# A change to a kernel

A Trainium2 kernel in raw Bass for eight cores. Each change is traced through the code before it is run; then its result is given, and at the end why.

## The inputs

From the reference program:

~~~python
kernel_name = 'mk_decoder_preln_d2_seqx_r8_25a1ff'
~~~

The reference program's inputs, by name, type and shape, before any split over the cores:

~~~text
x: float32 [16, 256, 128]
ctx_1024: float32 [16, 64, 128]
itok_BxSx64_0_2047: int32 [16, 256, 64]
mask_Bx1xSxS2_fk1: float32 [16, 1, 256, 64]
L0_attn_Wkv: float32 [128, 2048]
L0_attn_bkv: float32 [2048]
L0_attn_Wq: float32 [128, 1024]
L0_attn_bq: float32 [1024]
L0_attn_Wp: float32 [1024, 128]
L0_attn_bp: float32 [128]
L0_xattn_W_q: float32 [128, 128]
L0_xattn_W_kv_down: float32 [128, 128]
L0_xattn_W_kv_up: float32 [256, 128]
L0_xattn_W_out: float32 [128, 128]
L0_ffn_ln_scale: float32 [128]
L0_ffn_ln_bias: float32 [128]
L0_ffn_gate_w: float32 [8, 128]
L0_ffn_Wg: float32 [8, 128, 256]
L0_ffn_Wu: float32 [8, 128, 256]
L0_ffn_Wd: float32 [8, 256, 128]
L0_ffn_sWg: float32 [128, 256]
L0_ffn_sWu: float32 [128, 256]
L0_ffn_sWd: float32 [256, 128]
L1_attn_f_in_w: float32 [644, 128]
L1_attn_f_conv_w: float32 [384, 4]
L1_attn_f_conv_b: float32 [384]
L1_attn_f_dt_bias: float32 [4]
L1_attn_f_A_log: float32 [4]
L1_attn_f_Dp: float32 [4]
L1_attn_f_norm_w: float32 [256]
L1_attn_f_out_w: float32 [128, 256]
L1_attn_b_in_w: float32 [644, 128]
L1_attn_b_conv_w: float32 [384, 4]
L1_attn_b_conv_b: float32 [384]
L1_attn_b_dt_bias: float32 [4]
L1_attn_b_A_log: float32 [4]
L1_attn_b_Dp: float32 [4]
L1_attn_b_norm_w: float32 [256]
L1_attn_b_out_w: float32 [128, 256]
L1_xattn_W_q: float32 [128, 1024]
L1_xattn_W_k: float32 [128, 1024]
L1_xattn_W_v: float32 [128, 1024]
L1_xattn_W_o: float32 [1024, 128]
L1_ffn_gate_w: float32 [128, 8]
L1_ffn_gate_b: float32 [8]
L1_ffn_expert_w: float32 [8, 128, 128]
L1_ffn_expert_b: float32 [8, 128]
~~~

## The kernel

This version passes the check below. Parts that the changes do not touch are left out, as marked.

~~~python
from contextlib import ExitStack
import concourse.bass as bass
from concourse import mybir
F32 = mybir.dt.float32
F32R = mybir.dt.float32r
I32 = mybir.dt.int32
BF16 = mybir.dt.bfloat16
ALU = mybir.AluOpType
ACT = mybir.ActivationFunctionType
AX = mybir.AxisListType.X
LN_EXP = "natural_log_exp_and_others"
NCORES = 8
P = 128
BALL, S, D = 16, 256, 128
B = BALL // NCORES
U = S // P
NT = B * U
TOK = NT * P
K = 64
# ... lines 20 to 23 left out
    def sb(self, name, shape, dt=F32):
        return self.stack.enter_context(self.nc.sbuf_tensor(f"{self.prefix}_{name}", shape, dt))
    def ps(self, name, shape, dt=F32):
        return self.stack.enter_context(self.nc.psum_tensor(f"{self.prefix}_{name}", shape, dt))
    def sem(self, name):
        self.sems.append(self.nc.alloc_semaphore(f"{self.prefix}_{name}"))
        return self.sems[-1]
def bcast(ap, n, where):
    return ap.unsqueeze(where).to_broadcast(list(ap.shape[:where]) + [n] + list(ap.shape[where:]))
def product(pe, out, lhsT, rhs):
    for n, (a, b) in enumerate(((0, 1), (1, 0), (0, 0))):
        mm = pe.matmul(out, lhsT(a), rhs(b), start=(n == 0), stop=(n == 2))
# ... lines 36 to 40 left out
class Norm:
# ... lines 42 to 52 left out
    def count(self, dve, x, t):
        dve.bn_stats(self.stats[:, t, :], x).then_inc(self.sems.counted, 1)
# ... lines 55 to 60 left out
    def invert(self, act):
# ... lines 62 to 64 left out
        act.activation(self.rstd[:, :], self.ln[:, :], ACT.Exp, scale=-0.5).then_inc(self.sems.inverted, 1)
# ... lines 66 to 69 left out
class Weights:
# ... lines 71 to 76 left out
    def start(self, sp, group):
        for name in self.groups[group]:
            every = tuple(slice(None) for _ in self.dram[name].shape)
# ... lines 80 to 82 left out
def row_counter(m, w, bias):
    NEVER = -1e30
    PACK, BITS = 3, 7
    GROUPS = -(-K // PACK)
# ... lines 87 to 97 left out
    count = m.sb("count", [P, NT, GROUPS, PACK])
    log = wrap[:, :].rearrange("p (t k) -> p t k", k=K)
    step, counted, logged = m.sem("index_step"), m.sem("rows_counted"), m.sem("logged")
    named = count[:, :, :, :].rearrange("p t g r -> p t (g r)")[:, :, 0:K]
    def count_rows(dve):
# ... lines 103 to 133 left out
    def unpack(dve):
# ... lines 135 to 143 left out
        dve.tensor_copy(count[:, :, :, :].rearrange("p t g r -> p r g t"), digits[:, :, :, :]).then_inc(step, 1)
        dve.wait_ge(step, base + 5)
        dve.tensor_scalar(log, named, 1.0, None, ALU.max).then_inc(counted, 1)
        dve.tensor_scalar(bias[:, :, :], named, 0.0, NEVER, ALU.is_equal, ALU.mult).then_inc(counted, 1)
    def take_logs(act):
        act.wait_ge(counted, 1)
        act.activation(log, log, ACT.Ln).then_inc(logged, 1)
    def finish_bias(dve):
        dve.wait_ge(logged, 1)
        dve.wait_ge(counted, 2)
        dve.tensor_tensor(bias[:, :, :], bias[:, :, :], log, ALU.add).then_inc(counted, 1)
        dve.wait_ge(counted, 3)
    return count_rows, unpack, take_logs, finish_bias
def self_attention(nc, block, stack, x, ident, w, sems, own_norm, all_norm, next_norm, bias):
    H, HD = 16, 64
    HP = H // 2
    Q = B * H
    PP = P // BALL
    NALL = S // PP
    NCH = len(all_norm)
    CT = NALL // NCH
    HT = NALL // U
    NTURN = NALL // 4
# ... lines 167 to 193 stand in the diff
    own_ready, own_turned, own_high, own_low = (m.sem(n) for n in ("own_ready", "own_turned", "own_high", "own_low"))
    a_mm, a_high, a_low, qbias_mm, qbias_ready = (m.sem(n) for n in ("a_mm", "a_high", "a_low", "qbias_mm", "qbias_ready"))
    crow_mm, crow_ready, q_mm, q_ready, m_mm, m_ready = (m.sem(n) for n in ("crow_mm", "crow_ready", "q_mm", "q_ready", "m_mm", "m_ready"))
    xn_ready, xn_pool, xn_turned, xallT_ready, zeroed = (m.sem(n) for n in ("xn_ready", "xn_pool", "xn_turned", "xallT_ready", "zeroed"))
    scored, soft, exp_ready, probsT_ready = (m.sem(n) for n in ("scored", "soft", "exp_ready", "probsT_ready"))
# ... lines 199 to 213 stand in the diff
        w.start(sp, "sa_bq")
        sp.dma_start(wqT[:, :, :], w.dram["sa_wqT"]).then_inc(qk_loaded, 16)
        sp.dma_start(wkT[:, :, :], w.dram["sa_wkT"]).then_inc(qk_loaded, 16)
        for n in range(NCH):
            sp.dma_start(xall[:, CT * n : CT * n + CT, :], w.dram["x_all"][:, CT * n : CT * n + CT, :]).then_inc(all_loaded[n], 16)
        for name in w.groups:
            if name not in ("own", "sa_bq"):
                w.start(sp, name)
    @block.gpsimd
    def _(pool):
        pool.memset(one[:, :], 1.0).then_inc(zeroed, 1)
        pool.memset(spread[:, :, :, :, :], 0.0).then_inc(zeroed, 1)
# ... lines 226 to 234 stand in the diff
        pe.wait_ge(own_ready, NT)
        for t in range(NT):
            mm = pe.transpose(ps_s[1][:, P * t : P * t + P], xn[:, t, :], ident[:, :])
        mm.then_inc(own_turned, 1)
        w.wait(pe, "sa_bq")
        bq = w["sa_bq"]
        pe.wait_ge(qk_loaded, 32)
        for n, h in enumerate(heads):
            r, c = HD * (h % 2), h // 2
            bank, at = place(h)
            mm = pe.matmul(ps_o[:, bank, P * at : P * at + P], wqT[r : r + HD, c, :], wkT[r : r + HD, c, :], start=True, stop=True)
            if n % 4 == 3:
                mm.then_inc(a_mm, 1)
        for c in range(HP):
            mm = pe.matmul(ps_x[0][:, 2 * c : 2 * c + 2], wkT[:, c, :], bq[:, c, :], start=True, stop=True)
        mm.then_inc(qbias_mm, 1)
        def turn(j):
            n, last = 4 * j // CT, (4 * j + 3) % CT
            pe.wait_ge(xn_ready, OWN_TILES * n + min(OWN_TILES, last + 1))
            if last >= OWN_TILES:
                pe.wait_ge(xn_pool, (CT - OWN_TILES) * n + last + 1 - OWN_TILES)
            if j >= 2:
                pe.wait_ge(xallT_ready, j - 1)
            else:
                pe.wait_ge(qbias_ready, 1)
            for g in range(4):
                mm = pe.transpose(ps_x[j % 2][:, P * g : P * g + P], xall[:, 4 * j + g, :], ident[:, :])
            mm.then_inc(xn_turned, 1)
        def queries(n):
            bank, at = place(heads[n])
            pe.wait_ge(a_low, bank + 1)
            if n >= 2:
                pe.wait_ge(q_ready, n - 1)
            product(pe, ps_s[n % 2][:, :], lambda half: ah[:, half, bank, at, :], lambda half: xnT[:, half, :]).then_inc(q_mm, 1)
        pe.wait_ge(own_low, 1)
# ... lines 270 to 325 stand in the diff
        own_norm.invert(act)
        act.wait_ge(own_turned, 1)
        act.activation(xnT[:, 0, :], ps_s[1][:, :], ACT.Copy).then_inc(own_high, 1)
        for n in range(4):
            act.wait_ge(a_mm, n + 1)
            act.activation(ah[:, 0, n, :, :], ps_o[:, n, :].rearrange("p (c d) -> p c d", d=D), ACT.Copy).then_inc(a_high, 1)
        act.wait_ge(qbias_mm, 1)
        act.activation(qbias[:, :], ps_x[0][:, 0:H], ACT.Copy).then_inc(qbias_ready, 1)
        act.wait_ge(qbias_ready, 1)
        all_norm[0].invert(act)
# ... lines 336 to 365 stand in the diff
        w.wait(dve, "own")
        for t in range(NT):
            own_norm.count(dve, x[:, t, :], t)
        own_norm.finish(dve)
        own_norm.ready(dve)
        for t in range(NT):
            own_norm.tile(dve, xn[:, t, :], x[:, t, :], t).then_inc(own_ready, 1)
        def statistics(n):
            dve.wait_ge(all_loaded[n], 16)
            for g in range(CT):
                all_norm[n].count(dve, xall[:, CT * n + g, :], g)
            all_norm[n].finish(dve)
        def apply(n):
            all_norm[n].ready(dve)
            normalise(dve, n, range(OWN_TILES), xn_ready)
        def split_a(n):
            dve.wait_ge(a_high, n + 1)
            dve.tensor_tensor(ah[:, 1, n, :, :], ps_o[:, n, :].rearrange("p (c d) -> p c d", d=D), ah[:, 0, n, :, :],
                              ALU.subtract).then_inc(a_low, 1)
        dve.wait_ge(own_high, 1)
        dve.tensor_tensor(xnT[:, 1, :], ps_s[1][:, :], xnT[:, 0, :], ALU.subtract).then_inc(own_low, 1)
        statistics(0)
        split_a(0)
        apply(0)
        statistics(1)
        split_a(1)
        split_a(2)
        apply(1)
        statistics(2)
        split_a(3)
        apply(2)
# ... lines 397 to 403 stand in the diff
                dve.wait_ge(soft, 6 * u)
            dve.tensor_reduce(rowmax[:, :], logits, AX, ALU.max).then_inc(soft, 1)
            dve.wait_ge(soft, 6 * u + 1)
            dve.tensor_tensor(shifted[:, :, :], logits, bcast(rowmax[:, :], BALL, 2), ALU.subtract).then_inc(soft, 1)
            dve.wait_ge(exp_ready, u + 1)
            dve.tensor_reduce(rowsum[:, :], probs[:, :, :], AX, ALU.add).then_inc(soft, 1)
            dve.wait_ge(soft, 6 * u + 3)
            dve.reciprocal(rinv[:, :], rowsum[:, :]).then_inc(soft, 1)
            dve.wait_ge(soft, 6 * u + 4)
            dve.wait_ge(zeroed, 2)
            if u:
                dve.wait_ge(probsT_ready, u)
            for e in range(2):
                pick = lambda ap: ap.rearrange("p (i e) t -> p i e t", e=2)[:, :, e, :]
# ... lines 418 to 437 stand in the diff
        _, self.experts, f = w.dram["ge_wg"].shape
        self.halves = [keep.sb(f"{n}_halves", [D, 2, self.experts, f], F32R) for n in ("wg", "wu")]
        self.w = w
        self.lnb_rows = keep.sb("ln_bias_rows", [D, P])
        self.gateS = keep.sb("gate_scaled", [D, 8])
        self.gbias = keep.sb("gate_bias", [P, 8])
        self.parts = [(n, slice(e, e + 3)) for e in range(0, self.experts, 3) for n in range(2)]
    def begin(self, m):
        self.high, self.low = m.sem("w_high"), m.sem("w_low")
        self.gate_prep, self.gbias_mm, self.gbias_ready = m.sem("gate_prep"), m.sem("gbias_mm"), m.sem("gbias_ready")
    def scale_gate(self, dve):
        self.w.wait(dve, "ge")
        dve.tensor_copy(self.lnb_rows[:, :], bcast(self.w["ge_bias"][:, 0], P, 1)).then_inc(self.gate_prep, 1)
        dve.tensor_scalar(self.gateS[:, :], self.w["ge_gateT"][:, :], self.w["ge_scale"][:, 0:1], None, ALU.mult).then_inc(self.gate_prep, 1)
    def gate_bias(self, pe, bank):
        pe.wait_ge(self.gate_prep, 2)
        pe.matmul(bank[:, 0:8], self.lnb_rows[:, :], self.w["ge_gateT"][:, :], start=True, stop=True).then_inc(self.gbias_mm, 1)
    def copy_gate_bias(self, dve, bank):
        dve.wait_ge(self.gbias_mm, 1)
        dve.tensor_copy(self.gbias[:, :], bank[:, 0:8]).then_inc(self.gbias_ready, 1)
    def copy_high(self, act, i):
        n, some = self.parts[i]
        act.activation(self.halves[n][:, 0, some, :], self.raw[n][:, some, :], ACT.Copy).then_inc(self.high, 1)
    def subtract(self, pool, i):
        n, some = self.parts[i]
        pool.wait_ge(self.high, i + 1)
        pool.tensor_tensor(self.halves[n][:, 1, some, :], self.raw[n][:, some, :], self.halves[n][:, 0, some, :], ALU.subtract).then_inc(self.low, 1)
class CrossContext:
    H, HD = 16, 64
    HP = H // 2
    SCALE = 1.0 / HD**0.5
    def __init__(self, keep, w):
        self.w = w
        self.keyed = keep.sb("keyed", [D, B, self.H, K])
        self.valued = keep.sb("valued", [P, B, self.HP, D])
        self.mask = keep.sb("mask_scaled", [P, NT, K])
    def begin(self, m):
        self.blocks = {n: m.sb(f"{n}_blocks", [P, B, self.HP, 2, K]) for n in ("key", "value")}
        self.banks = [m.ps(f"ps_w{n}", [P, 512]) for n in range(2)]
        self.zeroed, self.project_mm, self.block_ready = m.sem("zeroed"), m.sem("kv_mm"), m.sem("kv_ready")
        self.masked = m.sem("masked")
        self.fold_mm, self.folded = m.sem("fold_mm"), m.sem("folded")
    def zero(self, pool):
        for blocks in self.blocks.values():
            pool.memset(blocks[:, :, :, :, :], 0.0).then_inc(self.zeroed, 1)
# ... lines 483 to 485 left out
    def project(self, pe, which):
        if which == "value":
            pe.wait_ge(self.block_ready, 4)
        else:
            self.w.wait(pe, "xa")
        weight = self.w["xa_wk" if which == "key" else "xa_wv"]
        for c in range(self.HP):
            mm = pe.matmul(self.banks[c // 4][:, P * (c % 4) : P * (c % 4) + P], weight[:, P * c : P * c + P], self.w["ctxT"][:, :],
                           start=True, stop=True)
            if c % 4 == 3:
                mm.then_inc(self.project_mm, 1)
    def copy_blocks(self, act, which, half):
        act.wait_ge(self.zeroed, 2)
        act.wait_ge(self.project_mm, (2 if which == "value" else 0) + half + 1)
        for e in range(2):
            rows = slice(K * e, K * e + K)
            src = self.banks[half][rows, :].rearrange("p (c b k) -> p c b k", c=4, b=B)
            act.activation(self.blocks[which][rows, :, 4 * half : 4 * half + 4, e, :].rearrange("p b c k -> p c b k"), src,
                           ACT.Copy).then_inc(self.block_ready, 1)
    def fold(self, pe, j):
# ... lines 506 to 508 left out
        bank = self.banks[j % 2]
        if j < 4:
            for i in range(2):
                c = 2 * j + i
                mm = pe.matmul(bank[:, 256 * i : 256 * i + 256], self.w["xa_wqT"][:, c, :], self.blocks["key"][:, :, c, :, :], start=True, stop=True)
        else:
            b, half = (j - 4) // 2, (j - 4) % 2
            for i in range(4):
                c = 4 * half + i
                mm = pe.matmul(bank[:, D * i : D * i + D], self.blocks["value"][:, b, c, :, :].rearrange("p e k -> p (e k)"), self.w["xa_wo"][:, c, :],
                               start=True, stop=True)
        mm.then_inc(self.fold_mm, 1)
    def copy_folded(self, act, j):
        act.wait_ge(self.fold_mm, j + 1)
        bank = self.banks[j % 2]
        if j < 4:
            op = act.activation(self.keyed[:, :, 4 * j : 4 * j + 4, :].rearrange("p b (c e) k -> p c b (e k)", c=2),
                                bank[:, :].rearrange("p (c b k) -> p c b k", c=2, b=B), ACT.Copy, scale=self.SCALE)
        else:
            b, half = (j - 4) // 2, (j - 4) % 2
            op = act.activation(self.valued[:, b, 4 * half : 4 * half + 4, :], bank[:, :].rearrange("p (c d) -> p c d", d=D), ACT.Copy)
        op.then_inc(self.folded, 1)
def gathered_attention(nc, block, stack, x, ident, w, sems, norm, next_norm, bias, halves, cross):
    H, HD = 16, 8
    HP, VW = H // 2, 2 * (HD + 1)
    SCALE = 1.0 / HD**0.5
    HK = H * K
# ... lines 536 to 538 left out
    keys = m.sb("keys", [P, B, H, K])
    vals = m.sb("vals", [P, B, HP, VW])
    xn = m.sb("xn", [P, B, U, D])
    xnT = m.sb("xnT", [P, B, U * P])
    qT = m.sb("qT", [P, B, U * P])
    logits = m.sb("logits", [P, 2, H, K])
    rowmax = m.sb("rowmax", [P, 2, H])
    shifted = m.sb("shifted", [P, 2, H, K])
    probs = m.sb("probs", [P, 2, HK])
    probsT = m.sb("probsT", [P, 2, HP, P])
    rinv = m.sb("rinv", [P, 2, HP, 2])
    o = m.sb("o", [P, U, D])
    oT = m.sb("oT", [P, U, P])
    ps_s = m.ps("ps_s", [P, H, K])
    ps_p = m.ps("ps_p", [P, HP, P])
    ps_m = m.ps("ps_m", [P, 512])
    ps_o = m.ps("ps_o", [P, 512])
    halves.begin(m)
    cross.begin(m)
    ps_v = ps_s[:, 8:12, :].rearrange("p (b e) k -> p b (e k)", b=B)
    ps_q = [ps_m[:, 0 : U * P], ps_o[:, 0 : U * P]]
    ctx_mm, ctx_ready, key_mm, key_ready = (m.sem(n) for n in ("ctx_mm", "ctx_ready", "key_mm", "key_ready"))
    val_mm, val_ready, keys_ready, ones_ready = (m.sem(n) for n in ("val_mm", "val_ready", "keys_ready", "ones_ready"))
    xn_ready, xn_turned, xnT_ready, q_mm, qT_ready = (m.sem(n) for n in ("xn_ready", "xn_turned", "xnT_ready", "q_mm", "qT_ready"))
    scored, logits_ready, max_ready, shifted_ready = (m.sem(n) for n in ("scored", "logits_ready", "max_ready", "shifted_ready"))
    exp_ready, probs_turned, probsT_ready = (m.sem(n) for n in ("exp_ready", "probs_turned", "probsT_ready"))
    attended, rinv_ready, o_ready = m.sem("attended"), m.sem("rinv_ready"), m.sem("o_ready")
    o_turned, oT_ready, projected, x_out = (m.sem(n) for n in ("o_turned", "oT_ready", "projected", "x_out"))
    hmask, pmask = w["ga_hmask"], w["ga_pmask"]
    @block.gpsimd
    def _(pool):
        w.wait(pool, "ga")
        w.wait(pool, "ge")
        for h2 in range(2):
            col = vals[:, :, :, h2 * (HD + 1) + HD].rearrange("p b c -> p (b c)")
            pool.tensor_copy(col, bcast(pmask[:, h2], B * HP, 1)).then_inc(ones_ready, 1)
        cross.zero(pool)
        pool.wait_ge(key_ready, 1)
        for b in range(B):
            pool.tensor_tensor(keys[:, b, :, :], bcast(kT[:, b, :], H, 1), bcast(hmask[:, :], K, 2), ALU.mult).then_inc(keys_ready, 1)
# ... lines 579 to 582 left out
    def _(pe):
        w.wait(pe, "ga")
        pe.matmul(ps_m[:, 0 : B * K], w["ga_downT"][:, :], w["ctxT"][:, :], start=True, stop=True).then_inc(ctx_mm, 1)
        cross.project(pe, "key")
        pe.wait_ge(ctx_ready, 2)
        pe.matmul(ps_s[:, 0:B, :], w["ga_upT"][:, 0:D], cT[:, :, 0, :], start=True, stop=True).then_inc(key_mm, 1)
# ... lines 589 to 591 left out
        halves.gate_bias(pe, ps_o)
        def turn_x(b):
# ... lines 594 to 596 left out
            for u in range(U):
                mm = pe.transpose(ps_p[:, 4 * b + u, :], xn[:, b, u, :], ident[:, :])
            mm.then_inc(xn_turned, 1)
        def queries(b):
# ... lines 601 to 603 left out
            pe.matmul(ps_q[b], w["ga_qT"][:, :], xnT[:, b, :], start=True, stop=True).then_inc(q_mm, 1)
        def scores(n):
            b, u = n // U, n % U
            if n:
                pe.wait_ge(logits_ready, n)
            else:
                pe.wait_ge(val_ready, 1)
                pe.wait_ge(ones_ready, 2)
            if u == 0:
                pe.wait_ge(qT_ready, b + 1)
                pe.wait_ge(keys_ready, b + 1)
            for half in range(2):
                mm = pe.matmul(ps_s[:, 8 * half : 8 * half + 8, :], qT[:, b, P * u : P * u + P], keys[:, b, 8 * half : 8 * half + 8, :],
                               start=True, stop=True)
            mm.then_inc(scored, 1)
        def turn_probs(n):
            pe.wait_ge(exp_ready, n + 1)
            if n:
                pe.wait_ge(probsT_ready, 2 * n)
            for c in range(HP):
                mm = pe.transpose(ps_p[:, c, :], probs[:, n % 2, P * c : P * c + P], ident[:, :])
                if c % 4 == 3:
                    mm.then_inc(probs_turned, 1)
        def attend(n):
            if n:
                pe.wait_ge(o_ready, n)
            pe.wait_ge(probsT_ready, 2 * n + 2)
            for c in range(HP):
                mm = pe.matmul(ps_o[:, VW * c : VW * c + VW], probsT[:, n % 2, c, :], vals[:, n // U, c, :], start=True, stop=True)
            mm.then_inc(attended, 1)
        def turn_o(b):
            pe.wait_ge(o_ready, U * b + U)
            if b:
                pe.wait_ge(x_out, b)
# ... lines 638 to 640 left out
        def project(b):
            pe.wait_ge(oT_ready, b + 1)
            for u in range(U):
                mm = pe.matmul(ps_m[:, 256 + P * u : 256 + P * u + P], oT[:, u, :], w["ga_outT"][:, :], start=True, stop=True)
            mm.then_inc(projected, 1)
        for b in range(B):
            turn_x(b)
            queries(b)
        scores(0)
        cross.project(pe, "value")
# ... lines 651 to 674 left out
    def _(act):
        act.wait_ge(ctx_mm, 1)
        for e in range(2):
            act.activation(cT[:, :, e, :], ps_m[:, 0 : B * K].rearrange("p (b k) -> p b k", b=B), ACT.Copy).then_inc(ctx_ready, 1)
        act.wait_ge(key_mm, 1)
        act.activation(kT[:, :, :], ps_s[:, 0:B, :], ACT.Copy).then_inc(key_ready, 1)
# ... lines 681 to 683 left out
        for b in range(B):
            act.wait_ge(xn_turned, b + 1)
            act.activation(xnT[:, b, :].rearrange("p (u q) -> p u q", u=U), ps_p[:, 4 * b : 4 * b + U, :], ACT.Copy).then_inc(xnT_ready, 1)
            act.wait_ge(q_mm, b + 1)
            act.activation(qT[:, b, :], ps_q[b], ACT.Copy, scale=SCALE).then_inc(qT_ready, 1)
        for half in range(2):
            cross.copy_blocks(act, "key", half)
        halves.copy_high(act, 1)
        for half in range(2):
            cross.copy_blocks(act, "value", half)
        def exp(n):
# ... lines 695 to 697 left out
            act.activation(probs[:, n % 2, :], shifted[:, n % 2, :, :].rearrange("p h k -> p (h k)"), ACT.Exp).then_inc(exp_ready, 1)
        def copy_probs(n):
            if n >= 2:
                act.wait_ge(attended, n - 1)
            for half in range(2):
                act.wait_ge(probs_turned, 2 * n + half + 1)
                act.activation(probsT[:, n % 2, 4 * half : 4 * half + 4, :], ps_p[:, 4 * half : 4 * half + 4, :], ACT.Copy).then_inc(probsT_ready, 1)
        def copy_o(b):
            act.wait_ge(o_turned, b + 1)
            act.activation(oT[:, :, :], ps_m[:, 0:256].rearrange("p (u q) -> p u q", u=U), ACT.Copy).then_inc(oT_ready, 1)
# ... lines 708 to 730 left out
    def _(dve):
# ... lines 732 to 735 left out
        for b in range(B):
            for u in range(U):
                norm.tile(dve, xn[:, b, u, :], x[:, B * u + b, :], B * u + b).then_inc(xn_ready, 1)
# ... lines 739 to 741 left out
        src = ps_v.rearrange("p b (c e d) -> p (b c) e d", e=2, d=HD)
        dve.tensor_tensor(dst, src, bcast(bcast(pmask[:, :], HD, 2), B * HP, 1), ALU.mult).then_inc(val_ready, 1)
        def shift(n):
            b, u = n // U, n % U
            dve.wait_ge(scored, n + 1)
            if n >= 2:
                dve.wait_ge(shifted_ready, n - 1)
                dve.wait_ge(exp_ready, n - 1)
            dve.tensor_tensor(logits[:, n % 2, :, :], ps_s[:, :, :], bcast(bias[:, B * u + b, :], H, 1), ALU.add).then_inc(logits_ready, 1)
# ... lines 751 to 755 left out
        def divide(n):
            u = n % U
            dve.wait_ge(attended, n + 1)
# ... lines 759 to 761 left out
            dve.reciprocal(rinv[:, n % 2, :, :], out[:, :, :, HD]).then_inc(rinv_ready, 1)
            dve.wait_ge(rinv_ready, n + 1)
            dve.tensor_tensor(o[:, u, :].rearrange("p (c e d) -> p c e d", c=HP, e=2), out[:, :, :, 0:HD],
                              bcast(rinv[:, n % 2, :, :], HD, 3), ALU.mult).then_inc(o_ready, 1)
        def add(b):
            dve.wait_ge(projected, b + 1)
            view = x[:, :, :].rearrange("p (u b) d -> p u b d", u=U)[:, :, b, :]
            dve.tensor_tensor(view, view, ps_m[:, 256:512].rearrange("p (u d) -> p u d", u=U), ALU.add).then_inc(x_out, 1)
            dve.wait_ge(x_out, b + 1)
            for u in range(U):
                next_norm.count(dve, x[:, B * u + b, :], B * u + b)
# ... lines 773 to 782 left out
def gated_experts(nc, block, stack, x, ident, w, sems, norm, next_norm, halves):
# ... lines 784 to 787 left out
    order = w["ge_order"]
# ... lines 789 to 791 left out
    xn = m.sb("xn", [P, NT, D])
# ... lines 793 to 802 left out
    xn_ready, xn_turned = m.sem("xn_ready"), m.sem("xn_turned")
# ... lines 804 to 807 left out
    def _(pe):
# ... lines 809 to 811 left out
        mm.then_inc(xn_turned, 1)
# ... lines 813 to 817 left out
        def up(e, c):
# ... lines 819 to 821 left out
            for raw, bank in zip((wgs, wus), ps_u[c]):
                product(pe, bank[:, :], lambda half: raw[:, half, e, P * c : P * c + P], lambda half: xT[:, half, :]).then_inc(up_mm, 1)
# ... lines 824 to 839 left out
    def _(act):
# ... lines 841 to 844 left out
        act.activation(gs[:, 3, :], gs[:, 2, :], ACT.Exp, scale=-0.5).then_inc(gate_root, 1)
        act.wait_ge(xn_turned, 1)
        act.activation(xnT[:, :], ps_u[0][0][:, :], ACT.Copy).then_inc(xnT_ready, 1)
        act.activation(xT[:, 0, :], ps_u[0][0][:, :], ACT.Copy).then_inc(xT_high, 1)
        act.wait_ge(gated, 6)
        act.activation(gt[:, 3, :, :], gt[:, 2, :, :], ACT.Exp).then_inc(gate_exp, 1)
# ... lines 851 to 858 left out
    def _(dve):
# ... lines 860 to 862 left out
        for t in range(NT):
            norm.tile(dve, xn[:, t, :], x[:, t, :], t).then_inc(xn_ready, 1)
# ... lines 865 to 924 left out
        def add(e):
            dve.wait_ge(down_mm, e + 1)
            if e:
                dve.wait_ge(added, e)
            if e == 0:
                dve.tensor_tensor(x[:, :, :], x[:, :, :], ps_y[0][:, :, :], ALU.add).then_inc(added, 1)
            else:
                for t in range(NT):
                    op = dve.scalar_tensor_tensor(x[:, t, :], ps_y[e % 3][:, t, :], weight[:, t, e - 1 : e], x[:, t, :], ALU.mult, ALU.add)
                op.then_inc(added, 1)
# ... lines 935 to 947 left out
INNER, STATE, TAPS, HEADS = 256, 64, 4, 4
HEADDIM = INNER // HEADS
CONV = INNER + 2 * STATE
def state_space(nc, block, stack, x, ident, w, sems, norm, next_norm):
# ... lines 952 to 957 left out
    xn = m.sb("xn", [P, NT, D])
# ... lines 959 to 965 left out
    sc = m.sb("scores", [P, DIRS, NT, P])
# ... lines 967 to 988 left out
    padded, xn_ready, xn_turned, xnT_ready = (m.sem(n) for n in ("padded", "xn_ready", "xn_turned", "xnT_ready"))
# ... lines 990 to 1002 left out
    ps_d, ps_y, ps_e, ps_s, ps_t = banks[0:2], banks[2:4], banks[4], banks[5], banks[6:8]
# ... lines 1004 to 1039 left out
    def _(pe):
# ... lines 1041 to 1044 left out
        mm.then_inc(xn_turned, 1)
        pe.wait_ge(xnT_ready, 1)
        def project(d):
            win = w[f"{dirs[d]}_in"]
            for c in range(CH):
                if d:
                    pe.wait_ge(in_ready, CH * (d - 1) + c + 1)
                    pe.wait_ge(own_tap, CH * (d - 1) + c + 1)
                pe.matmul(ps_in[c][:, :], win[:, INNER + P * c : INNER + P * c + P], xnT[:, :], start=True, stop=True).then_inc(in_mm, 1)
            for g in range(NT):
                if d and g % 2 == 0:
                    pe.wait_ge(z_ready, 2 * (d - 1) + g // 2 + 1)
                mm = pe.matmul(ps_z[g // 2][:, INNER * (g % 2) : INNER * (g % 2) + INNER], xnT[:, P * g : P * g + P], win[:, 0:INNER], start=True, stop=True)
                if g % 2:
                    mm.then_inc(z_mm, 1)
# ... lines 1060 to 1108 left out
        def carry(v, q):
            d, g = tile(v, q)
            if q == 0:
# ... lines 1112 to 1114 left out
                pe.matmul(ps_s[0:STATE, 0:INNER], xb[:, d, g, INNER:], ud[:, :, :], start=True, stop=True).then_inc(state_mm, 1)
            else:
                pe.wait_ge(state_ready, v + 1)
                pe.matmul(ps_s[:, INNER : 2 * INNER], cs[0:STATE, d, P * g : P * g + P], st[:, :], start=True, stop=True).then_inc(inter_mm, 1)
        def turn(v, q):
            n = 2 * v + q
            pe.wait_ge(y3_ready, n + 1)
            if v:
                pe.wait_ge(out_ready, n - 1)
            for c in range(2):
                mm = pe.transpose(ps_t[q][:, P * c : P * c + P], y3[:, q, P * c : P * c + P], ident[:, :])
            mm.then_inc(turned, 1)
# ... lines 1127 to 1172 left out
    def _(act):
        norm.invert(act)
        act.wait_ge(xn_turned, 1)
        act.activation(xnT[:, :], banks[7][:, :], ACT.Copy).then_inc(xnT_ready, 1)
        w.wait(act, "ss")
        act.activation(aneg[:, :, :], w["ss_a_log"][:, :, :], ACT.Exp).then_inc(a_sem, 1)
        act.wait_ge(prep, 4)
        act.activation(small[:, 3, :, :, :], small[:, 2, :, :, :], ACT.Exp, scale=-1.0).then_inc(a_sem, 1)
        act.wait_ge(a_sem, 2)
        act.activation(small[:, 4, :, :, :], small[:, 3, :, :, :], ACT.Ln, bias=1.0).then_inc(a_sem, 1)
        act.preload_act_table(ACT.Silu)
        act.wait_ge(padded, DIRS)
        def copy_projections(d):
            for c in range(CH):
                act.wait_ge(in_mm, CH * d + c + 1)
                act.activation(pad[:, d, c, :, first(d) : first(d) + S], ps_in[c][:, :].rearrange("p (b s) -> p b s", b=B), ACT.Copy).then_inc(in_ready, 1)
                act.activation(acc[:, d, c, :, :], ps_in[c][:, :].rearrange("p (b s) -> p b s", b=B), ACT.Identity,
                               scale=conv_w(d)[:, c, TAPS - 1 : TAPS], bias=conv_b(d)[:, c : c + 1]).then_inc(own_tap, 1)
# ... lines 1191 to 1196 left out
        def copy_c(d):
            act.wait_ge(c_mm, d + 1)
            act.activation(cs[:, d, :], ps_c[:, :], ACT.Copy).then_inc(c_ready, 1)
        def copy_turned(d, g):
            act.wait_ge(turned_in, NT * d + g + 1)
            act.activation(xb[:, d, g, :], ps_turned[d][g % 2][:, 0 : INNER + STATE], ACT.Copy).then_inc(xb_ready, 1)
# ... lines 1203 to 1215 left out
        def decays(v, q):
# ... lines 1217 to 1220 left out
            act.activation(ex[:, q, :, :], ps_d[q][:, :].rearrange("p (h i) -> p h i", h=HEADS), ACT.Exp).then_inc(ex_ready, 1)
            if v:
                act.wait_ge(ud_ready if q == 0 else inter_ready, v)
            act.activation(eb[:, q, :], ps_e[:, 0:HEADS], ACT.Exp).then_inc(edge_ready, 1)
        def copy_state(v):
# ... lines 1226 to 1228 left out
            act.activation(st[:, :], ps_s[0:STATE, 0:INNER], ACT.Copy).then_inc(state_ready, 1)
        def square(v, q):
# ... lines 1231 to 1237 left out
            act.activation(yT[:, q, :, :], ps_t[q][:, 0:INNER].rearrange("p (c j) -> p c j", c=2), ACT.Copy).then_inc(yT_ready, 1)
        def copy_out(v, q):
            d, g = tile(v, q)
            act.wait_ge(out_mm, 2 * v + q + 1)
            act.activation(y_out[:, d, g, :], ps_t[q][:, INNER : INNER + D], ACT.Copy).then_inc(out_ready, 1)
# ... lines 1243 to 1267 left out
        act.activation(rms[:, :, :], ln_mean[:, :, :], ACT.Exp, scale=-0.5).then_inc(inv, 1)
    @block.vector
    def _(dve):
        norm.finish(dve)
        norm.ready(dve)
        for g in range(NT):
            t = B * (g % U) + g // U
            norm.tile(dve, xn[:, g, :], x[:, t, :], t).then_inc(xn_ready, 1)
        w.wait(dve, "ss")
        def convolve(d):
            for c in range(CH):
                dve.wait_ge(in_ready, CH * d + c + 1)
                dve.wait_ge(own_tap, CH * d + c + 1)
                for n in range(TAPS - 1):
                    at = TAPS - 1 - n if d else n
                    src, dst = pad[:, d, c, :, at : at + S], acc[:, d, c, :, :]
                    if n:
                        dve.wait_ge(conv, (TAPS - 1) * (CH * d + c) + n)
                    dve.scalar_tensor_tensor(dst, src, conv_w(d)[:, c, n : n + 1], dst, ALU.mult, ALU.add).then_inc(conv, 1)
# ... lines 1287 to 1382 left out
class ThresholdExperts:
# ... lines 1384 to 1391 left out
        self.xn = m.sb("te_xn", [P, NT, D])
# ... lines 1393 to 1398 left out
        self.xn_ready, self.xn_turned, self.xnT_ready = (m.sem(f"te_{n}") for n in ("xn_ready", "xn_turned", "xnT_ready"))
        self.logits_mm, self.gated, self.gate_exp = (m.sem(f"te_{n}") for n in ("logits_mm", "gated", "gate_exp"))
        self.turned, self.wT_ready, self.expert_mm = (m.sem(f"te_{n}") for n in ("turned", "wT_ready", "expert_mm"))
        self.summed, self.bias_mm, self.biased, self.x_out = (m.sem(f"te_{n}") for n in ("summed", "bias_mm", "biased", "x_out"))
    def tiles(self, g):
        return range(self.G * g, self.G * g + self.G)
    def some(self, g):
# ... lines 1406 to 1411 left out
    def turn(self, pe, g):
        pe.wait_ge(self.xn_ready, self.G * g + self.G)
        for i, t in enumerate(self.tiles(g)):
            mm = pe.transpose(self.ps_t[g][:, P * i : P * i + P], self.xn[:, t, :], self.ident[:, :])
        mm.then_inc(self.xn_turned, 1)
# ... lines 1417 to 1439 left out
    def copy_turned(self, act, g):
        act.wait_ge(self.xn_turned, g + 1)
        act.activation(self.xnT[:, self.some(g), :], self.ps_t[g][:, 0 : self.G * P].rearrange("p (t q) -> p t q", q=P), ACT.Copy).then_inc(self.xnT_ready, 1)
# ... lines 1443 to 1482 left out
    def sum(self, dve, t):
        E = self.E
        dve.wait_ge(self.expert_mm, t + 1)
        for e in range(E):
            into, src = self.acc[:, e % 2, t, :], self.ps_e[t % 2][:, e, :]
            if e == 0:
                op = dve.scalar_tensor_tensor(into, src, self.weight[:, t, 0:1], self.x[:, t, :], ALU.mult, ALU.add)
            elif e == 1:
                op = dve.tensor_scalar(into, src, self.weight[:, t, 1:2], None, ALU.mult)
            else:
                dve.wait_ge(self.summed, E * t + e - 1)
                op = dve.scalar_tensor_tensor(into, src, self.weight[:, t, e : e + 1], into, ALU.mult, ALU.add)
            op.then_inc(self.summed, 1)
# ... lines 1496 to 1503 left out
def cross_attention(nc, block, stack, x, ident, w, sems, norm, next_norms, cross, out_dram, stored):
    H, HP = cross.H, cross.HP
    m = Scope(nc, stack, "xa", sems)
    xn = m.sb("xn", [P, NT, D])
    xnT = m.sb("xnT", [D, NT, P])
    rowmax = m.sb("rowmax", [P, 2, H])
    shifted = m.sb("shifted", [P, 2, H, K])
    probs = m.sb("probs", [P, 2, H, K])
# ... lines 1512 to 1514 left out
    probsT = m.sb("probsT", [P, HP, P])
    ps_s = [m.ps(f"ps_s{n}", [P, H, K]) for n in range(2)]
# ... lines 1517 to 1519 left out
    xn_ready, xn_turned, xnT_ready = (m.sem(n) for n in ("xn_ready", "xn_turned", "xnT_ready"))
    scored, max_ready, shifted_ready = (m.sem(n) for n in ("scored", "max_ready", "shifted_ready"))
    exp_ready, summed, rinv_ready, normed_ready = (m.sem(n) for n in ("exp_ready", "summed", "rinv_ready", "normed_ready"))
    probs_turned, probsT_ready, attended, x_out = (m.sem(n) for n in ("probs_turned", "probsT_ready", "attended", "x_out"))
# ... lines 1524 to 1527 left out
    def scale(eng, n, done):
# ... lines 1529 to 1539 left out
    def _(pe):
# ... lines 1541 to 1545 left out
        def scores(n):
            for half in range(2):
                mm = pe.matmul(ps_s[n % 2][:, 8 * half : 8 * half + 8, :], xnT[:, n, :], cross.keyed[:, n % B, 8 * half : 8 * half + 8, :],
                               start=False, stop=True)
            mm.then_inc(scored, 1)
# ... lines 1551 to 1558 left out
        def attend(n):
            if n >= 2:
                pe.wait_ge(x_out, n - 1)
            for c in range(HP):
                if c % 4 == 0:
                    pe.wait_ge(probsT_ready, 2 * n + c // 4 + 1)
                mm = pe.matmul(ps_y[n % 2][:, 0:D], probsT[:, c, :], cross.valued[:, n % B, c, :], start=(c == 0), stop=(c == HP - 1))
            mm.then_inc(attended, 1)
# ... lines 1567 to 1647 left out
        def add(n):
            dve.wait_ge(attended, n + 1)
            dve.tensor_tensor(x[:, n, :], x[:, n, :], ps_y[n % 2][:, 0:D], ALU.add).then_inc(x_out, 1)
            dve.wait_ge(x_out, n + 1)
            next_norms[n // te.G].count(dve, x[:, n, :], n % te.G)
# ... lines 1653 to 1680 left out
GROUPS = {
# ... lines 1682 to 1692 left out
def decoder(nc, dram, out_dram):
    sems = []
    with ExitStack() as stack:
# ... lines 1696 to 1713 left out
        bias = m.sb("row_bias", [P, NT, K])
# ... lines 1715 to 1725 left out
def kernel(**inp):
# ... lines 1727 to 1730 left out
    rows = lambda v: c(np.broadcast_to(v[None], (P,) + v.shape))
# ... lines 1732 to 1778 left out
        order = np.concatenate([x[own], x[: B * n], x[B * n + B :]]).transpose(1, 0, 2).reshape(-1, P, D)
# ... lines 1780 to 1789 left out
~~~

## The check

Each version is built for the chip and then run in the instruction-level simulator with its race detector on. The run must end, and the outputs must be finite and agree with the reference within bounds. A version can fail by a data race, a semaphore race, a deadlock, NaN or inf, wrong values, a read of memory that it has not written, or a refusal by the build. The simulator fills memory that was never written with NaN and refuses most reads of bytes that still belong to an earlier tile.

## Change 1, to the kernel above

~~~diff
--- before.py
+++ after.py
@@ -167,27 +167,30 @@
     NSTEP = HT // 2
     SCALE = 1.0 / HD**0.5
     m = Scope(nc, stack, "sa", sems)
+    xall = m.sb("x_all", [P, NALL, D])
+    xallT = m.sb("x_all_T", [D, NALL, P])
+    xn = m.sb("xn", [P, NT, D])
+    qbias = m.sb("q_bias", [D, H])
+    one = m.sb("one", [1, P])
+    crow = m.sb("const_row", [1, D])
+    qk = m.sb("queries", [D, S // 2, B, H, 2])
+    spread = m.sb("spread", [P, HT, 2, 2, BALL])
+    oT = qk[:, :, :, :, :].rearrange("d s b h e -> d (s b h e)").rearrange("d (b h s) -> d b h s", b=B, h=H)
+    count_rows, unpack_counts, take_logs, finish_bias = row_counter(m, w, bias)
     with ExitStack() as until_queries:
         early = Scope(nc, until_queries, "sa", sems)
         xnT = early.sb("xnT", [D, 2, NT * P], F32R)
         ah = early.sb("a_halves", [D, 2, 4, 4, D], F32R)
         wqT, wkT = early.sb("wqT", [P, HP, D]), early.sb("wkT", [P, HP, D])
-    probsT = m.sb("probsT", [P, U, HT, 4, 2 * Q])
-    xall = m.sb("x_all", [P, NALL, D])
-    xallT = m.sb("x_all_T", [D, NALL, P])
-    xn = m.sb("xn", [P, NT, D])
+    probsT = m.sb("probsT", [P, U, HT, 2 * Q])
     mh = m.sb("m_heads", [D, 4, 4, D])
-    qbias = m.sb("q_bias", [D, H])
-    one = m.sb("one", [1, P])
-    crow = m.sb("const_row", [1, D])
-    qk = m.sb("queries", [D, S, B, H])
     shifted = m.sb("shifted", [P, 2 * HT, BALL])
     probs = m.sb("probs", [P, 2 * HT, BALL])
     rowmax = m.sb("rowmax", [P, 2 * HT])
     rowsum = m.sb("rowsum", [P, 2 * HT])
     rinv = m.sb("rinv", [P, 2 * HT])
-    spread = m.sb("spread", [P, HT, 2, 2, BALL])
-    oT = qk
+    HALVES = 2
+    IN = HT // HALVES
     ps_o = m.ps("ps_o", [P, 4, 512])
     ps_s = [m.ps(f"ps_s{u}", [P, 512]) for u in range(2)]
     ps_x = [m.ps(f"ps_x{n}", [P, 512]) for n in range(2)]
@@ -199,15 +202,24 @@
     attended, o_copied, projected, x_out = (m.sem(n) for n in ("attended", "o_copied", "projected", "x_out"))
     qk_loaded = m.sem("qk_loaded")
     all_loaded = [m.sem(f"x_all_loaded{n}") for n in range(NCH)]
+    o_copied_dve = m.sem("o_copied_dve")
+    psum_bank = [ps_o[:, n, :] for n in range(4)] + [ps_s[0][:, :], ps_s[1][:, :], ps_x[0][:, :], ps_x[1][:, :]]
+    o_banks = [[(0, 1, 2, 3), (4, 5, 6, 7)], [(1, 2, 3, 4), (5, 6, 7, 0)]]
+    y_bank = [0, 1]
+    ACT_O = [[4, 2], [4, 2]]
     def place(h):
         return 2 * (h // 2 // 4) + h % 2, h // 2 % 4
     heads = sorted(range(H), key=place)
+    def o_view(u, half, k):
+        at = P * u + PP * IN * half
+        return oT[:, :, :, at : at + PP * IN].rearrange("d b h (i k e) -> d k (b h) i e", k=PP // 2, e=2)[:, k, :, :, :]
+    def o_bank(u, half, k):
+        return psum_bank[o_banks[u][half][k]].rearrange("d (i e q) -> d q i e", e=2, q=Q)
     OWN_TILES = 5
     def normalise(eng, n, tiles, ready):
         for g in tiles:
             tile = xall[:, CT * n + g, :]
             all_norm[n].tile(eng, tile, tile, g).then_inc(ready, 1)
-    count_rows, unpack_counts, take_logs, finish_bias = row_counter(m, w, bias)
     @block.sync
     def _(sp):
         w.start(sp, "own")
@@ -226,9 +238,6 @@
         for n in range(NCH):
             all_norm[n].ready(pool)
             normalise(pool, n, range(OWN_TILES, CT), xn_pool)
-        pool.wait_ge(q_mm, H)
-        for u in range(U):
-            pool.memset(probsT[:, u, :, :, :], 0.0).then_inc(zeroed, 1)
     @block.tensor
     def _(pe):
         w.wait(pe, "own")
@@ -270,56 +279,81 @@
         for n in range(4):
             for j in range(4):
                 queries(4 * n + j)
-            turn(2 * n)
-            turn(2 * n + 1)
+            if n >= 2:
+                turn(2 * n - 4)
+                turn(2 * n - 3)
         w.wait(pe, "sa_vp")
         wvT, wp, bv, bp = w["sa_wvT"], w["sa_wp"], w["sa_bv"], w["sa_bp"]
-        for n, h in enumerate(heads):
-            r, c = HD * (h % 2), h // 2
-            bank, at = place(h)
-            mm = pe.matmul(ps_o[:, bank, P * at : P * at + P], wvT[r : r + HD, c, :], wp[r : r + HD, c, :], start=True, stop=True)
-            if n % 4 == 3:
-                mm.then_inc(m_mm, 1)
-        pe.wait_ge(zeroed, 1)
-        pe.wait_ge(xallT_ready, NTURN)
-        for c in range(HP):
-            pe.matmul(ps_x[0][0:1, 0:D], bv[:, c : c + 1], wp[:, c, :], start=(c == 0), stop=False)
-        pe.matmul(ps_x[0][0:1, 0:D], one[:, 0:1], bp[:, :], start=False, stop=True).then_inc(crow_mm, 1)
-        pe.wait_ge(q_ready, H)
-        for u in range(U):
-            for i in range(HT):
+        def fold_values(n):
+            for i in range(4 * n, 4 * n + 4):
+                h = heads[i]
+                r, c = HD * (h % 2), h // 2
+                at_bank, at = place(h)
+                mm = pe.matmul(ps_o[:, at_bank, P * at : P * at + P], wvT[r : r + HD, c, :], wp[r : r + HD, c, :], start=True, stop=True)
+            mm.then_inc(m_mm, 1)
+        def fold_bias():
+            pe.wait_ge(zeroed, 1)
+            pe.wait_ge(xallT_ready, NTURN)
+            for c in range(HP):
+                pe.matmul(ps_x[0][0:1, 0:D], bv[:, c : c + 1], wp[:, c, :], start=(c == 0), stop=False)
+            pe.matmul(ps_x[0][0:1, 0:D], one[:, 0:1], bp[:, :], start=False, stop=True).then_inc(crow_mm, 1)
+        def scores(u, some):
+            for i in some:
                 for k in range(4):
                     for e in range(2):
-                        s, i_all = PP * (HT * u + i) + 2 * k + e, HT * u + i
+                        s2, i_all = PP // 2 * (HT * u + i) + k, HT * u + i
                         mm = pe.matmul(ps_s[u][Q * k : Q * k + Q, BALL * (2 * i + e) : BALL * (2 * i + e) + BALL],
-                                       qk[:, s, :, :].rearrange("d b h -> d (b h)"),
+                                       qk[:, s2, :, :, e].rearrange("d b h -> d (b h)"),
                                        xallT[:, i_all, BALL * (2 * k + e) : BALL * (2 * k + e) + BALL],
                                        start=True, stop=True, skip_group_check=True)
-            mm.then_inc(scored, 1)
-        pe.wait_ge(m_ready, 4)
-        pe.wait_ge(crow_ready, 1)
-        for u in range(U):
-            pe.wait_ge(probsT_ready, u + 1)
-            for j in range(NSTEP):
-                n = NSTEP * u + j
-                if n >= 4:
-                    pe.wait_ge(o_copied, n - 3)
-                for g in range(2):
-                    mm = pe.matmul(ps_o[:, n % 4, 256 * g : 256 * g + 256], xall[:, 2 * n + g, :],
-                                   probsT[:, u, 2 * j + g, :, :].rearrange("p k q -> p (k q)"), start=True, stop=True)
-                mm.then_inc(attended, 1)
+            return mm
+        pe.wait_ge(q_ready, H)
+        pe.wait_ge(xallT_ready, NTURN // 2)
+        for n in range(4):
+            turn(4 + n)
+            scores(0, range(4 * n, 4 * n + 2))
+            fold_values(n)
+            mm = scores(0, range(4 * n + 2, 4 * n + 4))
+        mm.then_inc(scored, 1)
+        pe.wait_ge(xallT_ready, NTURN)
+        scores(1, range(HT - 2))
+        fold_bias()
+        scores(1, range(HT - 2, HT)).then_inc(scored, 1)
+        def attend(u, half):
+            if u == 0 and half == 0:
+                pe.wait_ge(m_ready, 4)
+            elif u == 0:
+                pe.wait_ge(soft, 6 + 2)
+                pe.wait_ge(crow_ready, 1)
+            elif half == 0:
+                pe.wait_ge(o_copied, sum(ACT_O[0]))
+                pe.wait_ge(o_copied_dve, 8 - sum(ACT_O[0]))
+            else:
+                pe.wait_ge(x_out, B)
+            if half == 0:
+                pe.wait_ge(probsT_ready, u + 1)
+            for i in range(IN):
+                for k in range(4):
+                    rows, i_u = slice(2 * BALL * k, 2 * BALL * k + 2 * BALL), IN * half + i
+                    mm = pe.matmul(psum_bank[o_banks[u][half][k]][:, 2 * Q * i : 2 * Q * i + 2 * Q], xall[rows, HT * u + i_u, :],
+                                   probsT[rows, u, i_u, :], start=True, stop=True)
+            mm.then_inc(attended, 1)
+        def project(u):
+            pe.wait_ge(crow_ready, 1)
+            pe.wait_ge(o_copied, sum(map(sum, ACT_O[: u + 1])))
+            pe.wait_ge(o_copied_dve, 8 * (u + 1) - sum(map(sum, ACT_O[: u + 1])))
             for b in range(B):
-                if b == 0:
-                    pe.wait_ge(o_copied, NSTEP * (u + 1))
-                t = B * u + b
-                if t >= 2:
-                    pe.wait_ge(x_out, t - 1)
-                y = ps_x[t % 2][:, 0:D]
+                y = psum_bank[y_bank[u]][:, D * b : D * b + D]
                 pe.matmul(y, one[:, :], crow[:, :], start=True, stop=False)
                 for n, h in enumerate(heads):
-                    bank, at = place(h)
-                    mm = pe.matmul(y, oT[:, P * u : P * u + P, b, h], mh[:, bank, at, :], start=False, stop=(n == H - 1))
-                mm.then_inc(projected, 1)
+                    at_bank, at = place(h)
+                    mm = pe.matmul(y, oT[:, b, h, P * u : P * u + P], mh[:, at_bank, at, :],
+                                   start=False, stop=(n == H - 1))
+            mm.then_inc(projected, 1)
+        for u in range(U):
+            attend(u, 0)
+            attend(u, 1)
+            project(u)
     @block.scalar
     def _(act):
         act.preload_act_table_set(LN_EXP)
@@ -336,30 +370,44 @@
         def copy_queries(n):
             h = heads[n]
             act.wait_ge(q_mm, n + 1)
-            act.activation(qk[:, :, :, h].rearrange("d (u s) b -> d u b s", u=U),
-                           ps_s[n % 2][:, :].rearrange("d (u b s) -> d u b s", u=U, b=B), ACT.Identity,
-                           bias=qbias[:, h : h + 1]).then_inc(q_ready, 1)
+            src = ps_s[n % 2][:, :].rearrange("d (u b s e) -> d u b s e", u=U, b=B, e=2)
+            for u in range(U):
+                op = act.activation(qk[:, S // 4 * u : S // 4 * u + S // 4, :, h, :].rearrange("d s b e -> d b s e"), src[:, u, :, :, :],
+                                    ACT.Identity, bias=qbias[:, h : h + 1])
+            op.then_inc(q_ready, 1)
+        def copy_turned(j):
+            act.wait_ge(xn_turned, j + 1)
+            act.activation(xallT[:, 4 * j : 4 * j + 4, :], ps_x[j % 2][:, :].rearrange("p (i t) -> p i t", t=P),
+                           ACT.Copy).then_inc(xallT_ready, 1)
+        def copy_values(n):
+            act.wait_ge(m_mm, n + 1)
+            act.activation(mh[:, n, :, :], ps_o[:, n, :].rearrange("p (c d) -> p c d", d=D), ACT.Copy).then_inc(m_ready, 1)
+        def soften(u):
+            act.wait_ge(soft, 6 * u + 2)
+            act.activation(probs[:, :, :], shifted[:, :, :], ACT.Exp, scale=SCALE).then_inc(exp_ready, 1)
         for n in range(4):
             for j in range(4):
                 copy_queries(4 * n + j)
             if n < NCH - 1:
                 all_norm[n + 1].invert(act)
-            for j in (2 * n, 2 * n + 1):
-                act.wait_ge(xn_turned, j + 1)
-                act.activation(xallT[:, 4 * j : 4 * j + 4, :], ps_x[j % 2][:, :].rearrange("p (i t) -> p i t", t=P),
-                               ACT.Copy).then_inc(xallT_ready, 1)
+            if n >= 2:
+                copy_turned(2 * n - 4)
+                copy_turned(2 * n - 3)
         for n in range(4):
-            act.wait_ge(m_mm, n + 1)
-            act.activation(mh[:, n, :, :], ps_o[:, n, :].rearrange("p (c d) -> p c d", d=D), ACT.Copy).then_inc(m_ready, 1)
+            copy_turned(4 + n)
+            copy_values(n)
+        soften(0)
         act.wait_ge(crow_mm, 1)
         act.activation(crow[:, :], ps_x[0][0:1, 0:D], ACT.Copy).then_inc(crow_ready, 1)
-        for u in range(U):
-            act.wait_ge(soft, 6 * u + 2)
-            act.activation(probs[:, :, :], shifted[:, :, :], ACT.Exp, scale=SCALE).then_inc(exp_ready, 1)
-        for n in range(U * NSTEP):
-            act.wait_ge(attended, n + 1)
-            act.activation(oT[:, 2 * PP * n : 2 * PP * n + 2 * PP, :, :].rearrange("d s b h -> d (s b h)"), ps_o[:, n % 4, :],
-                           ACT.Copy).then_inc(o_copied, 1)
+        def copy_o(u, half):
+            act.wait_ge(attended, 2 * u + half + 1)
+            for k in range(ACT_O[u][half]):
+                act.activation(o_view(u, half, k), o_bank(u, half, k), ACT.Copy).then_inc(o_copied, 1)
+        copy_o(0, 0)
+        soften(1)
+        copy_o(0, 1)
+        copy_o(1, 0)
+        copy_o(1, 1)
         take_logs(act)
     @block.vector
     def _(dve):
@@ -397,7 +445,7 @@
         statistics(3)
         apply(3)
         count_rows(dve)
-        for u in range(U):
+        def softmax(u):
             dve.wait_ge(scored, u + 1)
             logits = ps_s[u][:, :].rearrange("p (g t) -> p g t", t=BALL)
             if u:
@@ -418,20 +466,28 @@
                 dve.tensor_tensor(spread[:, :, e, e, :], pick(probs[:, :, :]),
                                   pick(bcast(rinv[:, :], BALL, 2)), ALU.mult).then_inc(soft, 1)
             dve.wait_ge(soft, 6 * u + 6)
-            dve.wait_ge(zeroed, 3 + u)
-            for k in range(4):
-                rows = slice(Q * k, Q * k + Q)
-                op = dve.transpose(probsT[rows, u, :, k, :].rearrange("p i (e q) -> p i e q", e=2),
-                                   spread[rows, :, :, :, :].rearrange("p i e f t -> p i e (f t)"))
-            op.then_inc(probsT_ready, 1)
+            dve.transpose(probsT[:, u, :, :].rearrange("p i (e q) -> p i e q", e=2),
+                          spread[:, :, :, :, :].rearrange("p i e f t -> p i e (f t)")).then_inc(probsT_ready, 1)
+        def copy_o(u, half):
+            dve.wait_ge(attended, 2 * u + half + 1)
+            for k in range(ACT_O[u][half], 4):
+                dve.tensor_copy(o_view(u, half, k), o_bank(u, half, k)).then_inc(o_copied_dve, 1)
+        def add(u):
+            dve.wait_ge(projected, u + 1)
+            some = slice(B * u, B * u + B)
+            dve.tensor_tensor(x[:, some, :], x[:, some, :], psum_bank[y_bank[u]][:, 0 : B * D].rearrange("p (b d) -> p b d", b=B),
+                              ALU.add).then_inc(x_out, B)
+            dve.wait_ge(x_out, B * (u + 1))
+            for t in range(B * u, B * u + B):
+                next_norm.count(dve, x[:, t, :], t)
+        softmax(0)
+        softmax(1)
+        copy_o(0, 1)
         unpack_counts(dve)
-        for t in range(NT):
-            if t == B:
-                finish_bias(dve)
-            dve.wait_ge(projected, t + 1)
-            dve.tensor_tensor(x[:, t, :], x[:, t, :], ps_x[t % 2][:, 0:D], ALU.add).then_inc(x_out, 1)
-            dve.wait_ge(x_out, t + 1)
-            next_norm.count(dve, x[:, t, :], t)
+        add(0)
+        copy_o(1, 1)
+        finish_bias(dve)
+        add(1)
 class ExpertHalves:
     def __init__(self, keep, w):
         self.raw = [w["ge_wg"], w["ge_wu"]]
~~~

### Trace

1. The hunks, in order.
 - Allocation: `xall`, `xallT`, `xn`, `qbias`, `one`, `crow`, `qk`, `spread` and the counter tiles move ahead of `early`. `qk` becomes [D,128,2,16,2], `oT` a [d,b,h,s] view of it, and `probsT` shrinks to [P,2,16,64].
 - Semaphores and helpers: `o_copied_dve`, `psum_bank`, `o_banks`, `y_bank`, `ACT_O`, `o_view`, `o_bank`.
 - Pool: the `probsT` memsets go.
 - PE: turns are delayed, scores and value folds interleave, attention uses 32-row slices in four banks, and projection puts two batches in one bank.
 - ACT: query copies are split by u, and turn copies, exp and output copies are reordered.
 - DVE: one transpose, its share of output copies, and a paired `add` that increments `x_out` by B.

2. Constants: Q=32, PP=8, NALL=32, HT=16, IN=8, NTURN=8. The wait formulas and four `statistics` calls give NCH=4, CT=8.

3. Does reused SBUF hold live data? `early` is 4096+16384+4096+4096 = 28672 bytes per partition. Starting at the same place, `probsT` takes 0..8191, `mh` 8192..16383, `shifted` and `probs` up to 20479, and the row vectors lie over `wqT`. The old `probsT` alone was 32768 bytes, so space shrinks. `mh` is first written in `copy_values(0)`, after ACT waited `q_mm` 16, so no query product still reads `ah`. `shifted` and `probsT` are written after `scored` 1, behind `pe.wait_ge(q_ready, H)`. `one` and `spread`, set by Pool at the start, and the counter tiles lie outside the region. The overlaps are ordered.

4. Which zeros did the removed memsets supply? Old `probsT` had other-k columns that needed zero. Now rows `32k..32k+31` are contracted alone. The transpose gives `probsT[32k+16f+t,u,i,32e+q] = spread[32k+q,i,e,f,t]`, where only f=e is nonzero and the rest are zeros from the `spread` memset. The Trainium skill (VectorE page) says DVE transposes 32×32 blocks independently, so one 128-partition call equals the four former ones. All bytes of `probsT[:,u]` are written. `wait_ge(zeroed, 3+u)` went with the memsets, and `wait_ge(zeroed, 2)` remains satisfiable.

5. Query layout. Source columns split as u,b,s2(64),e; destination `qk[:, 64u:64u+64, :, h, :]` holds s=128u+2·s2+e. Scores read `s2=4(16u+i)+k`, so s=8(16u+i)+2k+e. For u=1,i=3,k=2,e=1 the row is 157, matching token columns 80..95 of tile 19. (b h) has uniform stride 2, giving 32 columns. Only the u=1 activation increments `q_ready`; ScalarE's queue is strict FIFO, so the u=0 copy precedes it.

6. Does delaying the turns deadlock? PE: queries 0–11, turns 0,1, queries 12–15, turns 2,3. ACT: copies 0–3, invert 1, copies 4–7, invert 2, copies 8–11, invert 3, turned 0,1, copies 12–15, turned 2,3. DVE's `apply(1)` needs invert 1, hence queries 0–3, hence `split_a(0)`, already issued. `apply(2)` needs queries 4–7 and `split_a(1)`; `apply(3)` needs queries 8–11 and `split_a(2)`. None of these needs a turn. Turn 0 needs only normalised tiles and `qbias_ready`.

7. Interleaved scores. `xallT_ready` 4 covers tiles 0..15, exactly what scores(0) reads. For n=0..3, PE issues turn 4+n, then fold n into `ps_o` bank n; ACT takes `copy_turned(4+n)` then `copy_values(n)`. Turn 7 waits for `xallT_ready` 6, met by turn 5's copy. `heads` sorted by `place` gives indices 4n..4n+3 bank n, with one h%2 and so one row group per bank. Scores(1) waits for 8. `fold_bias` accumulates in bank 6 without a foreign start in between.

8. Attention banks. attend(0,0) writes banks 0–3 after `m_ready` 4. attend(0,1) writes 4–7: `soft` 8 comes after both DVE reads of `ps_s[1]`, `crow_ready` frees bank 6, and `xallT_ready` 8 frees bank 7. Could different row tiles meet in one bank? The Trainium skill (PSUM page) warns of that collision. Within each call row group k has its own bank. Bank 4 passes from row group 0 to group 3 only after `o_copied` 6 and `o_copied_dve` 2; banks 1–3 likewise. Bank 0 is written by project(0), read by add(0), then written by attend(1,1) after `x_out` 2. No meeting.

9. Are row slices at 96 legal? The Trainium skill (TensorE page) lists row starts 0/32/64/96 and packs K=32 this way. Output is 128 partitions by 64 columns in one bank, eight of them filling 512. Every matmul has `start=True, stop=True`, so cleared bits harm no partial sum.

10. Output copies. Bank columns are 64i+32e+q. `o_view` addresses s=128u+64half+8i+2k+e with stride 256 over q=16b+h, the same order as the `qk` columns. At u=1, half=1, i=7, k=3, e=1 that is 255. `oT` aliases all of `qk`, but `attended` 1 follows every score matmul, and PE matmuls complete in order. ACT k=0,1 and DVE k=2,3 write disjoint 8-byte pieces and read different banks.

11. Counts. After u=0, `o_copied` is 6 and `o_copied_dve` 2; after u=1, 12 and 4. project asks 6 and 8−6=2, then 12 and 16−12=4. DVE's absent calls for half 0 would be `range(4,4)`, empty.

12. Tail cycle? ACT soften(0) needs `soft` 2, from scored 1. PE sends `crow_mm` without needing exp. ACT copy_o(0,0) needs attended 1, which needs `probsT_ready` 1, already reachable. soften(1) needs `soft` 8, no exp. DVE: softmax(1), copy_o(0,1), unpack, add(0) with projected 1, copy_o(1,1) with attended 4, which needs `x_out` 2 from add(0). `finish_bias` needs `logged`, which ACT issues after its last copy. add(1) needs projected 2, fed by copies already issued. No cycle.

13. Projection. Group b=1 starts in bank 0 after group b=0 finished, so clearing bits loses nothing. Results at 128b match `x[:, B*u+b, :]`. Project(1) uses bank 1, whose copy is counted in the waits. add(1) reads it after projected 2.

14. `then_inc(x_out, B)` increments by 2 on a compute instruction. The Trainium skill's overview gives compute increments as 1. Waits of 2 and 4 match the totals; whether the builder refuses a 2 is not shown by any printed line. This stays an open legality risk, not a finding.

15. No ordering, indexing or space fault was found. The riskiest access is the `oT` overlay on `qk` with bank reuse, closed by `attended`, the paired copy waits and `pe.wait_ge(x_out, B)`. The forecast is a pass, with the increment of 2 and the row start at 96 as residual build risks.

Verdict before the run: it passes the check (chance of passing: 83 in 100).

### Result

The version passed the check. It also gave the right result on a Trainium2 chip.

## Why change 1 passed

A near version failed with a data race:

~~~text
RaceCondition: Single-core race (core 0)
WRITE(sa_x_all) without proper synchronization with prior op WRITE(sa_wqT) that updates sa_qk_loaded to 16, but this WRITE only waited on sa_qk_loaded >= 0. Both are SDMA packets (numbered per (queue, engine) ring, over the whole run, in the order their producers registered them): prior is packets on HWDGE queue of SP (qSPDynamicHW) engines 0,1,2,3,4,5,6,7,8,9,10,11,12,13,14,15 (#3 on engine 0); current is packets on HWDGE queue of SP (qSPDynamicHW) engines 0,1,2,3,4,5,6,7,8,9,10,11,12,13,14,15 (#8 on engine 0): same ring (engine 0), but no packet from #3 up to (not including) #8 carries DMB o [cut]
[cut]
~~~

From that version to this one:

~~~diff
--- before.py
+++ after.py
@@ -168,4 +168,14 @@
     SCALE = 1.0 / HD**0.5
     m = Scope(nc, stack, "sa", sems)
+    xall = m.sb("x_all", [P, NALL, D])
+    xallT = m.sb("x_all_T", [D, NALL, P])
+    xn = m.sb("xn", [P, NT, D])
+    qbias = m.sb("q_bias", [D, H])
+    one = m.sb("one", [1, P])
+    crow = m.sb("const_row", [1, D])
+    qk = m.sb("queries", [D, S // 2, B, H, 2])
+    spread = m.sb("spread", [P, HT, 2, 2, BALL])
+    oT = qk[:, :, :, :, :].rearrange("d s b h e -> d (s b h e)").rearrange("d (b h s) -> d b h s", b=B, h=H)
+    count_rows, unpack_counts, take_logs, finish_bias = row_counter(m, w, bias)
     with ExitStack() as until_queries:
         early = Scope(nc, until_queries, "sa", sems)
@@ -174,12 +184,5 @@
         wqT, wkT = early.sb("wqT", [P, HP, D]), early.sb("wkT", [P, HP, D])
     probsT = m.sb("probsT", [P, U, HT, 2 * Q])
-    xall = m.sb("x_all", [P, NALL, D])
-    xallT = m.sb("x_all_T", [D, NALL, P])
-    xn = m.sb("xn", [P, NT, D])
     mh = m.sb("m_heads", [D, 4, 4, D])
-    qbias = m.sb("q_bias", [D, H])
-    one = m.sb("one", [1, P])
-    crow = m.sb("const_row", [1, D])
-    qk = m.sb("queries", [D, S // 2, B, H, 2])
     shifted = m.sb("shifted", [P, 2 * HT, BALL])
     probs = m.sb("probs", [P, 2 * HT, BALL])
@@ -187,6 +190,4 @@
     rowsum = m.sb("rowsum", [P, 2 * HT])
     rinv = m.sb("rinv", [P, 2 * HT])
-    spread = m.sb("spread", [P, HT, 2, 2, BALL])
-    oT = qk[:, :, :, :, :].rearrange("d s b h e -> d (s b h e)").rearrange("d (b h s) -> d b h s", b=B, h=H)
     HALVES = 2
     IN = HT // HALVES
@@ -220,5 +221,4 @@
             tile = xall[:, CT * n + g, :]
             all_norm[n].tile(eng, tile, tile, g).then_inc(ready, 1)
-    count_rows, unpack_counts, take_logs, finish_bias = row_counter(m, w, bias)
     @block.sync
     def _(sp):
~~~

The riskiest place is the smaller `probsT`. In the passing kernel, `early` (`xnT`, `ah`, `wqT`, `wkT`) took 28672 bytes per partition. The old `probsT`, allocated next over the same bytes, took 32768, so `xall` lay beyond them. The new `probsT` takes 8192 and ends well before `wqT`.

In the near version, `xall` followed it at 8192..24575. `wqT` sits at 20480..24575, exactly the last 4096-byte chunk of `xall`. SP issues `sp.dma_start(wqT[:, :, :], ...)` and then the `x_all` loads with no wait between them. The message names that pair, `WRITE(sa_x_all)` after `WRITE(sa_wqT)`, waiting only on `sa_qk_loaded >= 0`. With four chunks of 4096 bytes, the one at 20480 is n=3, and the packet numbers fit: `wqT` is #3, so `wkT` and the `x_all` loads n=0..3 would be #4 to #8. The deciding rule comes from the message and from the Trainium skill's DMA page: the same ring does not order two DMA writes, a wait on the completion semaphore does.

This version places `xall = m.sb("x_all", [P, NALL, D])` ahead of `early`, with the other tiles that the diff moves. Only `probsT`, `mh`, `shifted`, `probs` and the row vectors now reuse the bytes. Their first writes follow `q_mm` 16 on ACT (`mh`) or `scored` 1, which DVE waits for (`probs`, written by ACT, follows it through `soft` 2) and which stands behind `pe.wait_ge(q_ready, H)`.

The trace in hindsight. The forecast was right. Step 3 decided it: its recounted bytes and its list of reused tiles, which leaves out `xall`, are right, though it did not say that moving `xall` was what the smaller `probsT` required. One step has a false claim. Step 12 says "soften(1) needs `soft` 8, no exp"; `soft` 8 comes after `dve.wait_ge(exp_ready, u + 1)` for u=0, so it needs `exp_ready` 1. `soften(0)` stands earlier on ACT, so no cycle follows. The run settles the open doubt of step 14: `then_inc(x_out, B)`, an increment of 2, is accepted by the build and right on the chip, although the Trainium skill's overview says compute semaphores step by 1. It also settles the row start at 96.

To carry over. When a tile that reuses a closed scope's SBUF shrinks, recompute the offsets of every tile allocated after it, and check that none filled by an early unwaited DMA now overlaps the scope's tiles.
